# A change to a kernel

A Trainium2 kernel in raw Bass. Each change is traced through the code before it is run; then its result is given, and at the end why.

## The inputs

From the reference program:

~~~python
kernel_name = 'mk_perceiver_d1_seqx_r2_4ba89f'
~~~

The reference program's inputs, by name, type and shape:

~~~text
x: float32 [2, 512, 512]
ctx_1024: float32 [2, 8192, 512]
L0_attn_Wq: float32 [512, 512]
L0_attn_Wkv: float32 [512, 128]
L0_attn_Wo: float32 [512, 512]
L0_attn_norm_w: float32 [512]
L0_attn_norm_b: float32 [512]
L0_attn_out_norm_w: float32 [512]
L0_attn_out_norm_b: float32 [512]
L0_ffn_router_w: float32 [8, 512]
L0_ffn_w_gate: float32 [8, 1024, 512]
L0_ffn_w_up: float32 [8, 1024, 512]
L0_ffn_w_down: float32 [8, 512, 1024]
~~~

## The kernel

This version passes the check below. Parts that the changes do not touch are left out, as marked.

~~~python
from contextlib import ExitStack
import concourse.bass as bass
from concourse import mybir
F32 = mybir.dt.float32
F32R = mybir.dt.float32r
ALU = mybir.AluOpType
ACT = mybir.ActivationFunctionType
AX_X = mybir.AxisListType.X
P = 128
EPS = 1e-5
JITTER = 2.0 * 0.01
LOWEST = -3.0e38
def build(nc, x, ctxN_in, ctxT_in, Wq, Wkv, Wo, norm_w, norm_b, out_norm_w, out_norm_b, routerT, gate_upT, downT, out):
    B, S, D = x.shape
    L = ctxN_in.shape[1]
    E, NF = gate_upT.shape[:2]
    DH = Wkv.shape[1] // 2
    HEADS = Wq.shape[1] // DH
    SCALE = float(DH) ** -0.5
    KD = D // P
    NT = B * S // P
    TB = NT // B
    NC = L // P
    T = B * S
    PAIRS = HEADS // 2
    UNITS = HEADS * TB
    assert B == 2 and D == 512 and S == 512 and DH == 64 and KD == TB and NC % 4 == 0 and NF == 8
# ... lines 28 to 32 left out
    with ExitStack() as top:
        def sem(name):
            return top.enter_context(nc.semaphore(name))
        def sb(scope, name, shape, dt=F32):
            return scope.enter_context(nc.sbuf_tensor(name, shape, dt))
        def split_sb(scope, name, shape):
            return sb(scope, name + "_hi", shape, F32R), sb(scope, name + "_lo", shape, F32R)
        bank = [top.enter_context(nc.psum_tensor(f"bank{i}", [P, 512], F32)) for i in range(8)]
# ... lines 41 to 48 stand in the diff
        x_res = sb(top, "x_res", [P, NT, D])
        xT_hi, xT_lo = split_sb(top, "xT", [P, KD, T])
        xn = sb(top, "xn", [P, TB, D])
        ident = sb(top, "ident", [P, P])
# ... lines 53 to 56 left out
        NORMS = ("a", "b", "b2", "c", "y")
# ... lines 58 to 60 left out
        rstd = {n: sb(top, f"rstd_{n}", [P, NT]) for n in NORMS}
# ... lines 62 to 79 left out
        y_sb = wo_raw
# ... lines 81 to 83 left out
        wq_hi, wq_lo = split_sb(w1, "wq", [P, KD, D])
        wkv_hi, wkv_lo = split_sb(w1, "wkv", [P, KD, 2 * DH])
# ... lines 86 to 91 left out
        nb_row = sb(ab, "nb_row", [P, D])
        ow_row = sb(ab, "ow_row", [P, D])
        ob_row = sb(ab, "ob_row", [P, D])
# ... lines 95 to 105 left out
        q_o = sb(b_, "q_o", [P, PAIRS, 2, S], F32R)
        kT_hi, kT_lo = split_sb(b_, "kT", [P, S])
        vT = activated[:, 0, :]
        vp_hi, vp_lo = split_sb(b_, "vp", [P, TB, 3, DH])
        neg_max = sb(b_, "neg_max", [P, B * UNITS])
        row_sum = sb(b_, "row_sum", [P, B * UNITS])
        row_inv = sb(b_, "row_inv", [P, B * UNITS])
# ... lines 113 to 115 left out
        dnT_hi, dnT_lo = split_sb(c_, "dnT", [P, NF, D])
        hT_hi, hT_lo = split_sb(c_, "hT", [P, NF, T])
# ... lines 118 to 121 left out
        w_loaded, small_loaded = sem("w_loaded"), sem("small_loaded")
        norm_stat = {n: sem(f"norm_{n}_stat") for n in NORMS}
        norm_var = {n: sem(f"norm_{n}_var") for n in NORMS}
# ... lines 125 to 131 stand in the diff
        xT_lo_done = {n: sem(f"xT_{n}_lo") for n in "abc"}
        ctxT_loaded = [sem("ctxT_loaded0"), sem("ctxT_loaded1")]
        ctxN_loaded = [sem("ctxN_loaded0"), sem("ctxN_loaded1")]
        ctxT_hi_done, ctxT_lo_done = sem("ctxT_hi_done"), sem("ctxT_lo_done")
        ctxN_hi_done, ctxN_lo_done = sem("ctxN_hi_done"), sem("ctxN_lo_done")
        x1_done, gelu_done, hid_done = sem("x1_done"), sem("gelu_done"), sem("hid_done")
        hidT_hi_done, hidT_lo_done = sem("hidT_hi_done"), sem("hidT_lo_done")
# ... lines 139 to 145 stand in the diff
        pv_done, oT_hi_done, oT_lo_done = sem("pv_done"), sem("oT_hi_done"), sem("oT_lo_done")
        y_begun, y_done, y_copied, self_added = sem("y_begun"), sem("y_done"), sem("y_copied"), sem("self_added")
        gu_loaded = [sem("gu_loaded0"), sem("gu_loaded1")]
# ... lines 149 to 158 left out
        def f32(ap):
            return ap.bitcast(F32)
        def quarters(b):
# ... lines 162 to 192 stand in the diff
        block = top.enter_context(nc.Block())
        @block.sync
        def _(sp):
# ... lines 196 to 198 left out
            for t in range(TB):
                sp.dma_start(x_res[:, t, :], x_dram[:, t, :]).then_inc(x_loaded[t], 16)
            load_ctx(0, 0)
            sp.dma_start(x_res[:, TB:NT, :], x_dram[:, TB:NT, :]).then_inc(x_rest_loaded, 16)
# ... lines 203 to 206 left out
            for row, w in ((nw_row, norm_w), (nb_row, norm_b), (ow_row, out_norm_w), (ob_row, out_norm_b)):
                sp.dma_start(row[:], w.rearrange("(a d) -> a d", a=1).broadcast_to([P, D])).then_inc(small_loaded, 16)
            sp.dma_start(rw_raw[:], routerT.rearrange("(c p) e -> p c e", p=P)).then_inc(small_loaded, 16)
# ... lines 210 to 220 left out
            def load_down(e, k, first=False):
                if not first:
                    sp.wait_ge(dnT_lo_done, NF * e + 2 * k - 2)
                sp.dma_start(down_raw[:, 2 * (k % 2):2 * (k % 2) + 2, :],
                             downT_pairs[bass.ds(NF // 2 * e + k, 1)].rearrange("a p c d -> p (a c) d")).then_inc(down_loaded[k % 2], 16)
            sp.wait_ge(proj_done, USES * B)
# ... lines 227 to 239 left out
            for t in range(NT):
                sp.wait_ge(combined, NT * (E - 1) + t + 1)
                sp.dma_start(out_dram[:, t, :], x_res[:, t, :]).then_inc(stored, 16)
            sp.wait_ge(stored, 16 * NT)
        @block.gpsimd
        def _(pool):
            nc.gpsimd.memset(ident[:], 0.0).then_inc(const_ready, 1)
# ... lines 247 to 252 left out
            def power(n, g):
                pool.wait_ge(norm_var[n], g + 1)
                tiles = slice(group(n, g).start, group(n, g).stop)
                nc.gpsimd.tensor_tensor(rstd[n][:, tiles], var_eps[n][:, tiles], neg_half[:, 0:len(group(n, g))],
                                        ALU.pow).then_inc(norm_rstd[n], 1)
            def ctx_lo(g, k):
                pool.wait_ge(ctxN_hi_done, g + 1)
                nc.gpsimd.tensor_tensor(ctxN_lo[:, k % 2, :], ctxN_raw[:, (k // 2) % 2, k % 2, :],
                                        f32(ctxN_hi[:, k % 2, :]), ALU.subtract).then_inc(ctxN_lo_done, 1)
            def weight_lo(k):
# ... lines 263 to 265 left out
                nc.gpsimd.tensor_tensor(lo[:, c, :], raw[:, c, :], f32(hi[:, c, :]), ALU.subtract).then_inc(w_lo_done, 1)
                if k == 2 * KD - 1:
                    pool.wait_ge(w_hi_done, 2 * KD + 1)
                    nc.gpsimd.tensor_tensor(wkv_lo[:], wkv_raw[:], f32(wkv_hi[:]), ALU.subtract).then_inc(w_lo_done, 1)
# ... lines 270 to 274 left out
            with pool.Fori(1, NC // 4) as i:
                for k in range(4):
                    ctx_lo(4 * i + k, k)
            for k in range(9):
                ctx_lo(NC + k, k)
                if k == 2:
                    power("b", 0)
                if k == 4:
# ... lines 283 to 290 stand in the diff
            for w in (vp_hi, vp_lo):
# ... lines 292 to 313 stand in the diff
                    pool.wait_ge(inv_done, v + 1)
# ... lines 315 to 328 stand in the diff
        def _(act):
            def xT_hi_tile(n, t, banks):
                act.wait_ge(xn_turned[n], t + 1)
                nc.scalar.activation(xT_hi[:, :, tile_cols(t)], quarters(banks[t % len(banks)]), ACT.Copy).then_inc(xT_hi_done[n], 1)
            for t in range(TB):
                xT_hi_tile("a", t, bank)
            def ctxT_hi_step(g, k, landed, first=False):
# ... lines 336 to 338 left out
                nc.scalar.activation(ctxT_hi[:, k % 2], ctxT_raw[:, (k // 2) % 2, :, tile_cols(k % 2)],
                                     ACT.Copy).then_inc(ctxT_hi_done, 1)
            def gelu_step(g, k, first=False):
                act.wait_ge(x1_done, g + 1)
                if not first:
                    act.wait_ge(hid_done, g - 1)
                nc.scalar.activation(activated[:, k % 2, :], X1[k % 2][:, :], ACT.Gelu_apprx_tanh).then_inc(gelu_done, 1)
            def hid_hi_step(g, k, first=False):
                act.wait_ge(hid_done, g + 1)
                if not first:
                    act.wait_ge(cross_done, g - 1)
                nc.scalar.activation(hidT_hi[:, k % 2, :], hid[:, k % 2, :], ACT.Copy).then_inc(hidT_hi_done, 1)
            def weight_hi(k):
# ... lines 352 to 355 left out
                nc.scalar.activation(hi[:, c, :], raw[:, c, :], ACT.Copy).then_inc(w_hi_done, 1)
                if k == 2 * KD - 1:
                    nc.scalar.activation(wkv_hi[:], wkv_raw[:], ACT.Copy).then_inc(w_hi_done, 1)
# ... lines 359 to 368 left out
            for b in range(B):
                g0 = b * NC
                for k in range(HEAD_STEPS):
                    for t in CTX_TURN[b].get(k, ()):
# ... lines 373 to 376 left out
                with act.Fori(HEAD_STEPS // 4, NC // 4 - 1) as i:
                    for k in range(4):
                        cross_step(4 * i + (g0 + k), k, 16 * i + landed_at(g0 + k + 2))
                for k in range(NC - 4, NC):
                    last = b == B - 1
                    cross_step(g0 + k, k, landed_at(g0 + k + 2), ahead2=not last or k < NC - 2, ahead1=not last or k < NC - 1)
            def guT_hi_step(m, slot, landed, free=None):
                act.wait_ge(gu_loaded[slot], landed)
                if free is not None:
                    act.wait_ge(up_done, free)
# ... lines 387 to 411 stand in the diff
                    act.wait_ge(y_done, TB * b + t + 1)
                    if b == 1:
                        act.wait_ge(self_added, t + 1)
                    nc.scalar.activation(y_sb[:, t, :], Y_OF[b][t][:, :], ACT.Copy).then_inc(y_copied, 1)
            def normalised(n, i, tile, done):
                act.wait_ge(norm_shift[n], 1)
# ... lines 418 to 430 stand in the diff
                        w, i, h = v - SPLIT_LAG, (u - SPLIT_LAG) % TB, (u - SPLIT_LAG) // TB
                        act.wait_ge(prob_turned, w + 1)
                        if HEADS * b + h >= 2:
                            act.wait_ge(pv_done, HEADS * b + h - 1)
                        nc.scalar.activation(probT_hi[:, h % 2, :, tile_cols(i)], quarters(TURN[w % 2]),
                                             ACT.Copy).then_inc(probT_hi_done, 1)
# ... lines 437 to 442 left out
                    t = tile_at(u, (B2_SHIFT_AT, Y_SHIFT_AT)[b] + 1, 1)
                    if t is not None and b == 0:
# ... lines 445 to 451 stand in the diff
                        xT_hi_tile("bc"[b], (TB, 0)[b] + t, NORM_BANKS)
                    p = pair_out(u)
                    if p is not None:
                        act.wait_ge(pv_done, HEADS * b + 2 * p + 2)
                        nc.scalar.activation(q_o[:, p, 0, :], HEAD_OUT[p % 2][:, :], ACT.Copy).then_inc(oT_hi_done, 1)
# ... lines 457 to 460 left out
                    if b == 1 and u == UNITS:
                        nc.scalar.activation(rw[:, :, 0, :], rw_raw[:], ACT.Copy).then_inc(rw_hi_done, 1)
                        for m in range(2):
                            guT_hi_step(m, m, 16)
            def dnT_hi_step(e, c, landed, first):
# ... lines 466 to 468 left out
                nc.scalar.activation(dnT_hi[:, c, :], down_raw[:, c % 4, :], ACT.Copy).then_inc(dnT_hi_done, 1)
# ... lines 470 to 474 left out
            def hT_hi_step(c, s, n, v):
                act.wait_ge(act_done, v + 1)
                nc.scalar.activation(hT_hi[:, c, s * S:(s + 1) * S], hid[:, n % 2, :], ACT.Copy).then_inc(hT_hi_done, 1)
            def expert(e, first, last):
                for n, (c, s) in enumerate(hidden_order(first)):
                    v = 2 * NF * e + n
                    k = n - NF if first else n // 2
# ... lines 482 to 494 stand in the diff
                        nc.scalar.activation(r_exp[:], r_gap[:], ACT.Exp, scale=-1.0).then_inc(route_exp, 1)
            y_copy(1)
# ... lines 497 to 501 left out
        def _(dve):
# ... lines 503 to 505 left out
            def stat_end(n, g):
                tiles = group(n, g)
                dve.wait_ge(norm_stat[n], tiles.start + tiles.stop)
                for t in tiles:
                    V.bn_aggr(mv[n][:, t, :], stats[n][:, t, :]).then_inc(norm_stat[n], 1)
                dve.wait_ge(norm_stat[n], 2 * tiles.stop)
                tiles = slice(tiles.start, tiles.stop)
                V.tensor_scalar_add(var_eps[n][:, tiles], mv[n][:, tiles, 1], EPS).then_inc(norm_var[n], 1)
            def shift_tiles(n, g):
                dve.wait_ge(norm_rstd[n], g + 1)
                tiles = slice(group(n, g).start, group(n, g).stop)
                V.scalar_tensor_tensor(shift[n][:, tiles], mv[n][:, tiles, 0], -1.0, rstd[n][:, tiles],
                                       ALU.mult, ALU.mult).then_inc(norm_shift[n], 1)
            def norm_tile(n, t, done):
                V.tensor_scalar(xn[:, t % TB, :], x_res[:, t, :], mv[n][:, t, 0:1], rstd[n][:, t:t + 1],
                                ALU.subtract, ALU.mult).then_inc(done, 1)
            def xT_lo_tile(n, t, banks):
                dve.wait_ge(xT_hi_done[n], t + 1)
                V.tensor_tensor(xT_lo[:, :, tile_cols(t)], quarters(banks[t % len(banks)]), f32(xT_hi[:, :, tile_cols(t)]),
                                ALU.subtract).then_inc(xT_lo_done[n], 1)
            def b_first(b, t):
                norm_tile("b", TB * b + t, b_plain)
            def b_second_stat(b, t):
                dve.wait_ge(b_plain, TB * b + t + 1)
                stat_tile("b2", xn[:, t, :], TB * b + t)
            def b_scale(t):
                V.scalar_tensor_tensor(xn[:, t, :], xn[:, t, :], mv["b2"][:, t, 0:1], nw_row[:],
                                       ALU.subtract, ALU.mult).then_inc(b_scaled, 1)
            def b_last(t):
                dve.wait_ge(b_scaled, t + 1)
                V.scalar_tensor_tensor(xn[:, t, :], xn[:, t, :], rstd["b2"][:, t:t + 1], nb_row[:],
                                       ALU.mult, ALU.add).then_inc(xn_ready["b"], 1)
# ... lines 538 to 548 left out
            def ctxT_lo_step(g, k):
                dve.wait_ge(ctxT_hi_done, g + 1)
                V.tensor_tensor(ctxT_lo[:, k % 2], ctxT_raw[:, (k // 2) % 2, :, tile_cols(k % 2)], f32(ctxT_hi[:, k % 2]),
                                ALU.subtract).then_inc(ctxT_lo_done, 1)
# ... lines 553 to 557 left out
            def hid_step(g, k, first=False):
# ... lines 559 to 561 left out
                V.tensor_tensor(hid[:, k % 2, :], X1[k % 2][:, :], activated[:, k % 2, :], ALU.mult).then_inc(hid_done, 1)
            def hid_lo_step(g, k):
                dve.wait_ge(hidT_hi_done, g + 1)
                V.tensor_tensor(hidT_lo[:, k % 2, :], hid[:, k % 2, :], f32(hidT_hi[:, k % 2, :]),
                                ALU.subtract).then_inc(hidT_lo_done, 1)
# ... lines 567 to 579 left out
            def b_norm_part(k):
                tiles = range(TB)
                if k == 1:
                    for t in tiles:
                        dve.wait_ge(cross_added, t + 1)
# ... lines 585 to 594 left out
                elif k == 4:
                    dve.wait_ge(small_loaded, 16 * 5)
# ... lines 597 to 614 left out
            for b in range(B):
                g0 = b * NC
                if b == 1:
                    dve.wait_ge(cross_done, NC)
                    for t in range(TB):
                        xt = x_res[:, t, :]
                        V.tensor_tensor(xt, ACC[t][:, :], xt, ALU.add).then_inc(cross_added, 1)
                for k in range(HEAD_STEPS):
                    for t in CTX_TURN[b].get(k, ()):
# ... lines 624 to 626 left out
                with dve.Fori(HEAD_STEPS // 4, NC // 4 - 1) as i:
                    for k in range(4):
                        cross_step(4 * i + (g0 + k), k, 16 * i + landed_at(g0 + k + 1))
                for k in range(NC - 4, NC):
                    last = b == B - 1
                    cross_step(g0 + k, k, landed_at(g0 + k + 1), ahead2=not last or k < NC - 2, ahead1=not last or k < NC - 1)
            def guT_lo_step(m, slot):
                dve.wait_ge(guT_hi_done, m + 1)
                V.tensor_tensor(guT_lo[:, slot], gu_raw[:, slot], f32(guT_hi[:, slot]), ALU.subtract).then_inc(guT_lo_done, 1)
# ... lines 636 to 654 stand in the diff
                    if t == 0:
                        dve.wait_ge(cross_done, B * NC)
                    xt = x_res[:, TB + ADD_ORDER[t], :]
                    V.tensor_tensor(xt, ACC[ADD_ORDER[t]][:, :], xt, ALU.add).then_inc(cross_added, 1)
                t = tile_at(u, B_STAT_AT, 1)
                if t is not None:
                    dve.wait_ge(cross_added, TB + t + 1)
                    stat_tile("b", x_res[:, TB + ADD_ORDER[t], :], TB + ADD_ORDER[t])
                if u == B_STAT_AT + TB:
                    stat_end("b", 1)
                t = tile_at(u, B_FIRST_AT, 1)
                if t is not None:
# ... lines 667 to 670 left out
                t = tile_at(u, B2_STAT_AT, 1)
                if t is not None:
                    b_second_stat(1, t)
                if u == B2_STAT_AT + TB:
# ... lines 675 to 680 stand in the diff
                    dve.wait_ge(y_copied, t + 1)
                    stat_tile("y", y_sb[:, t, :], t)
                if u == Y_STAT_AT + TB:
# ... lines 684 to 694 stand in the diff
                    if t == 0:
                        dve.wait_ge(norm_rstd["c"], 1)
                        dve.wait_ge(xn_turned["b"], NT)
                    norm_tile("c", t, xn_ready["c"])
# ... lines 699 to 705 stand in the diff
                        dve.wait_ge(sim_done, v + 1)
                        V.tensor_reduce(neg_max[:, v:v + 1], SIM[u % 3][:, :], AX_X, ALU.max, negate=True).then_inc(max_done, 1)
# ... lines 708 to 710 left out
                    if 0 <= u - SPLIT_LAG < UNITS:
                        w, i, h = v - SPLIT_LAG, (u - SPLIT_LAG) % TB, (u - SPLIT_LAG) // TB
# ... lines 713 to 719 stand in the diff
                    if t is not None:
                        xT_lo_tile("bc"[b], (TB, 0)[b] + t, NORM_BANKS)
                    p = pair_out(u - 1)
                    if p is not None:
                        dve.wait_ge(oT_hi_done, PAIRS * b + p + 1)
                        V.tensor_tensor(q_o[:, p, 1, :], HEAD_OUT[p % 2][:, :], f32(q_o[:, p, 0, :]),
                                        ALU.subtract).then_inc(oT_lo_done, 1)
                    if b == 0 and u == UNITS:
                        k_lo(1)
                    if b == 1 and u == UNITS:
                        dve.wait_ge(rw_hi_done, 1)
                        V.tensor_tensor(rw[:, :, 1, :], rw_raw[:], f32(rw[:, :, 0, :]), ALU.subtract).then_inc(rw_lo_done, 1)
                        for m in range(2):
                            guT_lo_step(m, m)
# ... lines 734 to 737 left out
            def route_parts():
                step = [0]
                def then(ins):
                    step[0] += 1
                    ins.then_inc(route_step, 1)
                    dve.wait_ge(route_step, step[0])
# ... lines 744 to 778 left out
            def hidden_step(c, s, n, v, first):
# ... lines 780 to 783 left out
                V.tensor_tensor(hid[:, n % 2, :], UP[n % 2][:, :], activated[:, n % 2, :], ALU.mult).then_inc(act_done, 1)
                dve.wait_ge(hT_hi_done, v + 1)
                V.tensor_tensor(hT_lo[:, c, s * S:(s + 1) * S], hid[:, n % 2, :],
                                f32(hT_hi[:, c, s * S:(s + 1) * S]), ALU.subtract).then_inc(hT_lo_done, 1)
            def last_norm_part(n):
                tiles = range(TB, NT)
                if n == 0:
                    for t in tiles:
                        dve.wait_ge(y_copied, t + 1)
                        stat_tile("y", y_sb[:, t % TB, :], t)
                    stat_end("y", 1)
                elif n == 1:
                    for t in tiles:
                        V.scalar_tensor_tensor(y_sb[:, t % TB, :], y_sb[:, t % TB, :], mv["y"][:, t, 0:1], ow_row[:],
                                               ALU.subtract, ALU.mult).then_inc(y_scaled, 1)
                elif n == 2:
# ... lines 800 to 818 stand in the diff
                        norm_tile("c", t, xn_ready["c"])
            def expert(e, first, last):
                for n, (c, s) in enumerate(hidden_order(first)):
                    v = 2 * NF * e + n
                    k = n - NF if first else n // 2
                    if first and n == NORM_TURN:
                        for t in range(TB, NT):
                            xT_lo_tile("c", t, Y_OF[1])
                    if first and n == LOGITS_AT:
# ... lines 828 to 840 stand in the diff
                    elif n % 2 == 1 and not (last and k + 2 >= NF):
                        guT_lo_step(NF * e + (NF + k + 2), k % 2)
# ... lines 843 to 846 left out
                for t in range(NT):
                    dve.wait_ge(down_done, NT * e + (t + 1))
                    xt = x_res[:, t, :]
                    V.scalar_tensor_tensor(xt, DOWN_OUT[t % 2][:, :], expert_w[:, t:t + 1], xt,
                                           ALU.mult, ALU.add).then_inc(combined, 1)
# ... lines 852 to 856 left out
        def _(pe):
            def product(out_ap, pairs, start=True, stop=True):
                n = len(pairs)
                for i, ((l_hi, l_lo), (r_hi, r_lo)) in enumerate(pairs):
                    nc.tensor.matmul(out_ap, l_lo, r_hi, start=start and i == 0, stop=False)
                    nc.tensor.matmul(out_ap, l_hi, r_lo, start=False, stop=False)
                    last = nc.tensor.matmul(out_ap, l_hi, r_hi, start=False, stop=stop and i == n - 1)
                return last
            def turn(dst, src):
                for i in range(4):
                    last = nc.tensor.transpose(dst[:, tile_cols(i)], src[:, tile_cols(i)], ident[:])
                return last
            def xn_turn(n, t, banks):
                pe.wait_ge(xn_ready[n], t + 1)
                if t >= len(banks):
                    pe.wait_ge(xT_lo_done[n], t - len(banks) + 1)
                turn(banks[t % len(banks)], xn[:, t % TB, :]).then_inc(xn_turned[n], 1)
            def xT_cols(c, lo, n):
                return xT_hi[:, c, lo:lo + n], xT_lo[:, c, lo:lo + n]
# ... lines 876 to 879 left out
            def x1_step(b, g, k, first=False):
                pe.wait_ge(ctxT_lo_done, g + 1)
                if not first:
                    pe.wait_ge(hid_done, g - 1)
                product(X1[k % 2][:, :],
                        [((ctxT_hi[:, k % 2, c, :], ctxT_lo[:, k % 2, c, :]), xT_cols(c, b * S, S))
                         for c in range(KD)]).then_inc(x1_done, 1)
            def cross_out(g, k, start, stop):
                pe.wait_ge(hidT_lo_done, g + 1)
                pe.wait_ge(ctxN_lo_done, g + 1)
                for t in range(TB):
                    last = product(ACC[t][:, :],
                                   [((hidT_hi[:, k % 2, tile_cols(t)], hidT_lo[:, k % 2, tile_cols(t)]),
                                     (ctxN_hi[:, k % 2, :], ctxN_lo[:, k % 2, :]))], start=start, stop=stop)
# ... lines 894 to 913 stand in the diff
                    x1_step(b, g + 1, k + 1, first)
                if b == 1 and start:
                    pe.wait_ge(cross_added, TB)
                cross_out(g, k, start, stop)
            x1_step(0, 0, 0, first=True)
            for b in range(B):
                g0 = b * NC
                for k in range(HEAD_STEPS):
                    for t in CTX_TURN[b].get(k, ()):
                        xn_turn("ab"[b], t, TURN)
                    cross_step(b, g0 + k, k, start=(k == 0), first=(b == 0 and k == 0))
                with pe.Fori(HEAD_STEPS // 4, NC // 4 - 1) as i:
                    for k in range(4):
                        cross_step(b, 4 * i + (g0 + k), k)
                for k in range(NC - 4, NC - 1):
                    cross_step(b, g0 + k, k)
                if b == 0:
                    pe.wait_ge(xT_lo_done["a"], NT)
                    cross_step(1, g0 + NC - 1, NC - 1, stop=True)
# ... lines 933 to 941 stand in the diff
                    last = product(Y_OF[b][t][:, :],
                                   [((q_o[:, p, 0, tile_cols(t)], q_o[:, p, 1, tile_cols(t)]), (wo_hi[:, p, :], wo_lo[:, p, :]))
                                    for p in range(PAIRS - 1)], stop=False)
                last.then_inc(y_begun, 1)
            def y_end(b):
                pe.wait_ge(oT_lo_done, PAIRS * (b + 1))
                p = PAIRS - 1
                for t in range(TB):
                    product(Y_OF[b][t][:, :],
                            [((q_o[:, p, 0, tile_cols(t)], q_o[:, p, 1, tile_cols(t)]), (wo_hi[:, p, :], wo_lo[:, p, :]))],
                            start=False).then_inc(y_done, 1)
            pe.wait_ge(pads_zero, 4)
            for b in range(B):
                for u in range(PIPE):
                    v = UNITS * b + u
# ... lines 957 to 969 stand in the diff
                        nc.tensor.matmul(SIM[u % 3][:, :], q, kT_lo[:], start=True, stop=False)
                        nc.tensor.matmul(SIM[u % 3][:, :], q, kT_hi[:], start=False, stop=True).then_inc(sim_done, 1)
                    if u >= OUT_LAG:
                        h, j = (u - OUT_LAG) // TB, (u - OUT_LAG) % TB
                        if j == 0:
                            pe.wait_ge(probT_lo_done, TB * (HEADS * b + h + 1))
                            n = PAIRS * b + h // 2
# ... lines 977 to 979 left out
                        last = product(HEAD_OUT[(h // 2) % 2][:, :],
                                       [((vp_hi[:, j, pad].rearrange("p a d -> p (a d)"),
                                          vp_lo[:, j, pad].rearrange("p a d -> p (a d)")),
                                         (probT_hi[:, h % 2, j, :], probT_lo[:, h % 2, j, :]))],
                                       start=h % 2 == 0 and j == 0, stop=h % 2 == 1 and j == TB - 1)
                        if j == TB - 1:
                            last.then_inc(pv_done, 1)
                    if 0 <= u - TURN_LAG < UNITS:
                        w = v - TURN_LAG
                        pe.wait_ge(prob_done, w + 1)
# ... lines 990 to 1001 stand in the diff
                    if b == 0 and u == UNITS + 3:
                        v_turn(1)
                if b == 0:
                    q_pair(1, 0)
                else:
# ... lines 1007 to 1014 stand in the diff
                    pe.wait_ge(act_done, v - 1)
                for kind, bank_of, done in ((0, GATE, gate_done), (1, UP, up_done)):
                    product(bank_of[n % 2][:, :],
                            [((guT_hi[:, slot, kind, j, :], guT_lo[:, slot, kind, j, :]), xT_cols(j, s * S, S))
                             for j in range(KD)]).then_inc(done, 1)
            def expert(e, first, last):
                for n, (c, s) in enumerate(hidden_order(first)):
                    if first:
                        if n == NORM_TURN:
                            pe.wait_ge(y_copied, NT)
                            for t in range(TB, NT):
                                xn_turn("c", t, Y_OF[1])
                        if n == LOGITS_AT:
                            pe.wait_ge(xT_lo_done["c"], NT)
                            pe.wait_ge(rw_lo_done, 1)
                            for half in range(2):
                                for j in range(KD):
# ... lines 1032 to 1034 left out
                                    last = nc.tensor.matmul(TURN[half][0:2 * E, :], both, x_hi, start=False, stop=(j == KD - 1))
                                last.then_inc(logits_done, 1)
                        if n == LOGITS_AT + 1:
                            pe.wait_ge(logits_copied, 2)
                            for t in range(NT):
                                last = nc.tensor.transpose(TURN[0][:, 2 * E * t:2 * E * (t + 1)], logitT[:, tile_cols(t)],
                                                           ident[0:2 * E, 0:2 * E])
                            last.then_inc(logits_turned, 1)
                        pe.wait_ge(guT_lo_done, n + 1)
                    elif n % 2 == 0:
                        pe.wait_ge(guT_lo_done, NF * e + (NF + c + 1))
                    slot = n % 2 if first else c % 2
                    hidden(e, n, slot, s, first)
                for t in range(NT):
                    if t == 0:
                        pe.wait_ge(dnT_lo_done, NF * e + NF)
                        pe.wait_ge(hT_lo_done, 2 * (NF * e + NF) - 1)
                    if t == TB:
                        pe.wait_ge(hT_lo_done, 2 * (NF * e + NF))
                    if not (first and t < 2):
                        pe.wait_ge(combined, NT * e + (t - 1))
                    product(DOWN_OUT[t % 2][:, :],
                            [((hT_hi[:, c, tile_cols(t)], hT_lo[:, c, tile_cols(t)]), (dnT_hi[:, c, :], dnT_lo[:, c, :]))
                             for c in range(NF)]).then_inc(down_done, 1)
# ... lines 1059 to 1093 left out
~~~

## The check

Each version is built for the chip and then run in the instruction-level simulator with its race detector on. The run must end, and the outputs must be finite and agree with the reference within bounds. A version can fail by a data race, a semaphore race, a deadlock, NaN or inf, wrong values, a read of memory that it has not written, or a refusal by the build. The simulator fills memory that was never written with NaN and refuses most reads of bytes that still belong to an earlier tile.

## Change 1, to the kernel above

~~~diff
--- before.py
+++ after.py
@@ -41,8 +41,8 @@
         TURN = bank[0:2]
         X1, ACC = bank[2:4], bank[4:8]
         SIM, HEAD_OUT = bank[2:4] + bank[6:7], bank[4:6]
-        PROJ_OF = ([bank[0], bank[1], bank[0], bank[7], bank[7], bank[7]],
-                   [bank[7], bank[6], bank[7], bank[6], bank[7], bank[7]])
+        K_BANK, V_BANK = (bank[0], bank[7]), (bank[1], bank[6])
+        Q_BANK = ((bank[2], bank[4], bank[5], bank[7]), (bank[7], bank[4], bank[5], bank[7]))
         NORM_BANKS = bank[7:8]
         Y_OF = (bank[2:4] + bank[0:2], bank[0:2] + bank[6:8])
         GATE, UP, DOWN_OUT = bank[2:4], bank[4:6], bank[6:8]
@@ -125,7 +125,7 @@
         norm_rstd = {n: sem(f"norm_{n}_rstd") for n in NORMS}
         norm_shift = {n: sem(f"norm_{n}_shift") for n in ("b2", "y")}
         b_plain, b_scaled, b_weighted = sem("norm_b_plain"), sem("norm_b_scaled"), sem("norm_b_weighted")
-        y_scaled, y_weighted, y_normed = sem("norm_y_scaled"), sem("norm_y_weighted"), sem("norm_y_done")
+        y_scaled, y_weighted, x_biased = sem("norm_y_scaled"), sem("norm_y_weighted"), sem("x_biased")
         xn_ready = {n: sem(f"xn_{n}_ready") for n in "abc"}
         xn_turned = {n: sem(f"xn_{n}_turned") for n in "abc"}
         xT_hi_done = {n: sem(f"xT_{n}_hi") for n in "abc"}
@@ -139,7 +139,7 @@
         cross_done, cross_added = sem("cross_done"), sem("cross_added")
         w_hi_done, w_lo_done, pads_zero = sem("w_hi_done"), sem("w_lo_done"), sem("pads_zero")
         proj_done, proj_hi_done, proj_lo_done = sem("proj_done"), sem("proj_hi_done"), sem("proj_lo_done")
-        vT_done = sem("vT_done")
+        vT_done, v_turned, v_hi_done, v_lo_done = sem("vT_done"), sem("v_turned"), sem("v_hi_done"), sem("v_lo_done")
         sim_done, max_done, exp_done = sem("sim_done"), sem("max_done"), sem("exp_done")
         inv_done, prob_done = sem("inv_done"), sem("prob_done")
         prob_turned, probT_hi_done, probT_lo_done = sem("prob_turned"), sem("probT_hi_done"), sem("probT_lo_done")
@@ -162,31 +162,34 @@
             return b[:, :].rearrange("p (c q) -> p c q", c=4)
         def tile_cols(t):
             return slice(t * P, (t + 1) * P)
-        USES = 2 + PAIRS
-        LOS = 2 + 1 + 2 * PAIRS
+        USES = 1 + PAIRS
+        LOS = 2 + 2 * PAIRS
+        def split_to(p):
+            return 2 + 2 * (p + 1)
         TURN_LAG, SPLIT_LAG = 5, 4
         OUT_LAG = SPLIT_LAG + TB + 2
         PIPE = UNITS + OUT_LAG
         def pair_out(u):
             w = u - OUT_LAG + 1
             return w // (2 * TB) if w >= 0 and w % (2 * TB) == 2 * TB - 1 else None
-        ADD_AT, B_STAT_AT, B_FIRST_AT, B2_STAT_AT, B2_SHIFT_AT = 0, 1, 8, 9, 16
-        Y_STAT_AT, Y_SHIFT_AT, C_STAT_AT, C_NORM_AT = 0, 7, 12, 25
-        TURN_AT = (21, 27)
-        Q_AT = ({1: 4, 2: 10, 3: 16}, {2: 3, 3: 8})
+        ADD_AT, B_STAT_AT, B_FIRST_AT, B2_STAT_AT, B2_SHIFT_AT, B_BIAS_AT = 0, 1, 7, 8, 15, 19
+        Y_STAT_AT, Y_SHIFT_AT, Y_ADD_AT, C_STAT_AT, C_NORM_AT = 4, 11, 15, 16, 26
+        X_BIAS_AT = 22
+        TURN_AT = (22, 29)
+        Q_AT = {1: 1, 2: 3, 3: 10}
         def tile_at(u, first, every):
             t = (u - first) // every
             return t if u >= first and (u - first) % every == 0 and t < TB else None
-        ADD_ORDER = (2, 3, 0, 1)
-        def q_at(b, u):
-            return [p for p in Q_AT[b] if Q_AT[b][p] == u]
+        ADD_ORDER = (2, 0, 1, 3)
+        def q_at(u):
+            return [p for p in Q_AT if Q_AT[p] == u]
         def group(n, g):
             if n == "a":
                 return (range(0, TB // 2), range(TB // 2, TB), range(TB, NT))[g]
             return range(TB * g, TB * g + TB)
         def hidden_order(e_first):
             return [(c, s) for s in range(2) for c in range(NF)] if e_first else [(c, s) for c in range(NF) for s in range(2)]
-        NORM_TURN, LOGITS_AT, ROUTE_AT = NF - 1, NF, NF + 1
+        NORM_TURN, LOGITS_AT, ROUTE_AT = NF - 2, NF, NF + 1
         CTX_TURN = ({5: (TB, TB + 1), 6: (TB + 2, TB + 3)}, {6: (0, 1), 7: (2, 3)})
         def landed_at(g):
             return 16 * (g // 4 + 1)
@@ -283,8 +286,14 @@
                     power("b2", 0)
                 if k >= 1:
                     weight_lo(k - 1)
+            def x_bias(t):
+                pool.wait_ge(b_plain, t + 1)
+                nc.gpsimd.tensor_tensor(x_res[:, t, :], x_res[:, t, :], ob_row[:], ALU.add).then_inc(x_biased, 1)
+            pool.wait_ge(small_loaded, 16 * 5)
             for k in range(9, 12):
                 ctx_lo(NC + k, k)
+                x_bias(k - 9)
+            x_bias(TB - 1)
             with pool.Fori(NC // 4 + 3, B * NC // 4) as i:
                 for k in range(4):
                     ctx_lo(4 * i + k, k)
@@ -292,22 +301,11 @@
                 for side in (0, 2):
                     nc.gpsimd.memset(f32(w[:, :, side, :]), 0.0).then_inc(pads_zero, 1)
             def b_weight(t):
-                if t == 0:
-                    pool.wait_ge(small_loaded, 16 * 5)
                 pool.wait_ge(b_scaled, TB + t + 1)
                 nc.gpsimd.tensor_tensor(xn[:, t, :], xn[:, t, :], nw_row[:], ALU.mult).then_inc(b_weighted, 1)
-            def b_bias(t):
-                pool.wait_ge(b_weighted, t + 1)
-                nc.gpsimd.tensor_tensor(xn[:, t, :], xn[:, t, :], nb_row[:], ALU.add).then_inc(xn_ready["b"], 1)
             def y_weight(t):
                 pool.wait_ge(y_scaled, t + 1)
                 nc.gpsimd.tensor_tensor(y_sb[:, t, :], y_sb[:, t, :], ow_row[:], ALU.mult).then_inc(y_weighted, 1)
-            def y_bias(t):
-                pool.wait_ge(y_weighted, t + 1)
-                nc.gpsimd.tensor_tensor(y_sb[:, t, :], y_sb[:, t, :], ob_row[:], ALU.add).then_inc(y_normed, 1)
-            def y_add(t):
-                pool.wait_ge(y_normed, t + 1)
-                nc.gpsimd.tensor_tensor(x_res[:, t, :], x_res[:, t, :], y_sb[:, t, :], ALU.add).then_inc(self_added, 1)
             for b in range(B):
                 for u in range(UNITS):
                     v = UNITS * b + u
@@ -315,14 +313,15 @@
                     p = prob[:, v % SLOTS, :]
                     nc.gpsimd.tensor_tensor(p, p, row_inv[:, v:v + 1].broadcast_to([P, S]), ALU.mult).then_inc(prob_done, 1)
                     for n, at in ((("b", B_STAT_AT + TB), ("b2", B2_STAT_AT + TB)),
-                                  (("y", Y_STAT_AT + TB), ("c", C_STAT_AT + 3 * TB - 2)))[b]:
+                                  (("y", Y_STAT_AT + TB), ("c", C_STAT_AT + 2 * TB - 1)))[b]:
                         if u == at:
                             power(n, 1 - b)
-                    for step, first, every in (((b_weight, B2_SHIFT_AT + 1, 2), (b_bias, B2_SHIFT_AT + 2, 2)),
-                                               ((y_weight, Y_SHIFT_AT + 1, 3), (y_bias, Y_SHIFT_AT + 2, 3), (y_add, Y_SHIFT_AT + 3, 3)))[b]:
-                        t = tile_at(u, first, every)
-                        if t is not None:
-                            step(t)
+                    t = tile_at(u, (B2_SHIFT_AT, Y_SHIFT_AT)[b] + 1, 2)
+                    if t is not None:
+                        (b_weight, y_weight)[b](t)
+                    t = tile_at(u, X_BIAS_AT, 2)
+                    if t is not None and b == 1:
+                        x_bias(TB + t)
             power("y", 1)
             power("c", 1)
         @block.scalar
@@ -387,25 +386,25 @@
                 nc.scalar.activation(guT_hi[:, slot], gu_raw[:, slot], ACT.Copy).then_inc(guT_hi_done, 1)
             def k_hi(b):
                 act.wait_ge(proj_done, USES * b + 1)
-                ps = PROJ_OF[b][0]
+                ps = K_BANK[b]
                 nc.scalar.activation(vT[DH:P, :], ps[DH:P, :], ACT.Copy).then_inc(vT_done, 1)
                 for half in (slice(0, DH), slice(DH, P)):
                     nc.scalar.activation(kT_hi[half, :], ps[0:DH, :], ACT.Copy).then_inc(proj_hi_done, 1)
             def v_hi(b):
-                act.wait_ge(proj_done, USES * b + 2)
+                act.wait_ge(v_turned, b + 1)
                 if b == 1:
                     act.wait_ge(pv_done, HEADS)
-                nc.scalar.activation(vp_hi[:, :, 1, :], PROJ_OF[b][1][:, 0:TB * DH].rearrange("p (t d) -> p t d", t=TB),
-                                     ACT.Copy).then_inc(proj_hi_done, 1)
+                nc.scalar.activation(vp_hi[:, :, 1, :], V_BANK[b][:, 0:TB * DH].rearrange("p (t d) -> p t d", t=TB),
+                                     ACT.Copy).then_inc(v_hi_done, 1)
             def q_hi(b, p):
-                act.wait_ge(proj_done, USES * b + 3 + p)
+                act.wait_ge(proj_done, USES * b + 2 + p)
                 if b == 1:
                     if p < PAIRS - 1:
                         act.wait_ge(y_begun, 1)
                     else:
                         act.wait_ge(y_done, TB)
                 for r, half in enumerate((slice(0, DH), slice(DH, P))):
-                    nc.scalar.activation(q_o[half, p, r, :], PROJ_OF[b][2 + p][half, :], ACT.Copy,
+                    nc.scalar.activation(q_o[half, p, r, :], Q_BANK[b][p][half, :], ACT.Copy,
                                          scale=SCALE).then_inc(proj_hi_done, 1)
             def y_copy(b):
                 for t in range(TB):
@@ -418,13 +417,12 @@
                 nc.scalar.activation(tile, tile, ACT.Identity, bias=shift[n][:, i:i + 1],
                                      scale=rstd[n][:, i:i + 1]).then_inc(done, 1)
             k_hi(0)
+            q_hi(0, 0)
             v_hi(0)
-            q_hi(0, 0)
             for b in range(B):
                 if b == 1:
                     q_hi(1, 0)
                     y_copy(0)
-                    q_hi(1, 1)
                 for u in range(PIPE):
                     v = UNITS * b + u
                     if 0 <= u - SPLIT_LAG < UNITS:
@@ -445,7 +443,7 @@
                         normalised("b2", TB + t, xn[:, t, :], b_scaled)
                     elif t is not None:
                         normalised("y", t, y_sb[:, t, :], y_scaled)
-                    for p in q_at(b, u):
+                    for p in q_at(u):
                         q_hi(b, p)
                     t = tile_at(u, TURN_AT[b], 2)
                     if t is not None:
@@ -482,13 +480,13 @@
                     if first and n == NORM_TURN:
                         for t in range(TB, NT):
                             xT_hi_tile("c", t, Y_OF[1])
+                    if first:
+                        guT_hi_step(n + 2, n % 2, 16 * (n // 2 + 2), n + 1)
                     if k >= 0 and (first or n % 2 == 0):
                         dnT_hi_step(e, k, 32 * e + 16 * (k // 4 + 1), first)
                     silu_step(n, v, first and n < 2)
                     hT_hi_step(c, s, n, v)
-                    if first:
-                        guT_hi_step(n + 2, n % 2, 16 * (n // 2 + 2), n + 1)
-                    elif n % 2 == 1 and not (last and k + 2 >= NF):
+                    if not first and n % 2 == 1 and not (last and k + 2 >= NF):
                         guT_hi_step(NF * e + NF + k + 2, k % 2, 64 * e + 16 * (NF // 2 + k // 2 + 2), v + 1)
                     if first and n == ROUTE_AT + 3:
                         act.wait_ge(route_gap, 1)
@@ -636,19 +634,19 @@
             def k_lo(b):
                 dve.wait_ge(proj_hi_done, LOS * b + 2)
                 for half in (slice(0, DH), slice(DH, P)):
-                    V.tensor_tensor(kT_lo[half, :], PROJ_OF[b][0][0:DH, :], f32(kT_hi[0:DH, :]), ALU.subtract).then_inc(proj_lo_done, 1)
+                    V.tensor_tensor(kT_lo[half, :], K_BANK[b][0:DH, :], f32(kT_hi[0:DH, :]), ALU.subtract).then_inc(proj_lo_done, 1)
             def v_lo(b):
-                dve.wait_ge(proj_hi_done, LOS * b + 3)
-                V.tensor_tensor(vp_lo[:, :, 1, :], PROJ_OF[b][1][:, 0:TB * DH].rearrange("p (t d) -> p t d", t=TB),
-                                f32(vp_hi[:, :, 1, :]), ALU.subtract).then_inc(proj_lo_done, 1)
+                dve.wait_ge(v_hi_done, b + 1)
+                V.tensor_tensor(vp_lo[:, :, 1, :], V_BANK[b][:, 0:TB * DH].rearrange("p (t d) -> p t d", t=TB),
+                                f32(vp_hi[:, :, 1, :]), ALU.subtract).then_inc(v_lo_done, 1)
             def q_lo(b, p):
-                dve.wait_ge(proj_hi_done, LOS * b + 3 + 2 * p + 2)
+                dve.wait_ge(proj_hi_done, LOS * b + split_to(p))
                 for r, (own, other) in enumerate(((slice(0, DH), slice(DH, P)), (slice(DH, P), slice(0, DH)))):
-                    V.scalar_tensor_tensor(q_o[other, p, r, :], PROJ_OF[b][2 + p][own, :], SCALE, f32(q_o[own, p, r, :]),
+                    V.scalar_tensor_tensor(q_o[other, p, r, :], Q_BANK[b][p][own, :], SCALE, f32(q_o[own, p, r, :]),
                                            ALU.mult, ALU.subtract).then_inc(proj_lo_done, 1)
             k_lo(0)
+            q_lo(0, 0)
             v_lo(0)
-            q_lo(0, 0)
             def b_behind(u):
                 t = tile_at(u, ADD_AT, 1)
                 if t is not None:
@@ -675,6 +673,10 @@
                     stat_end("b2", 1)
                 if u == B2_SHIFT_AT:
                     shift_tiles("b2", 1)
+                t = tile_at(u, B_BIAS_AT, 2)
+                if t is not None:
+                    dve.wait_ge(b_weighted, t + 1)
+                    V.tensor_tensor(xn[:, t, :], xn[:, t, :], nb_row[:], ALU.add).then_inc(xn_ready["b"], 1)
             def c_behind(u):
                 t = tile_at(u, Y_STAT_AT, 1)
                 if t is not None:
@@ -684,11 +686,16 @@
                     stat_end("y", 0)
                 if u == Y_SHIFT_AT:
                     shift_tiles("y", 0)
-                t = tile_at(u, C_STAT_AT, 3)
+                t = tile_at(u, Y_ADD_AT, 2)
+                if t is not None:
+                    dve.wait_ge(y_weighted, t + 1)
+                    dve.wait_ge(x_biased, t + 1)
+                    V.tensor_tensor(x_res[:, t, :], x_res[:, t, :], y_sb[:, t, :], ALU.add).then_inc(self_added, 1)
+                t = tile_at(u, C_STAT_AT, 2)
                 if t is not None:
                     dve.wait_ge(self_added, t + 1)
                     stat_tile("c", x_res[:, t, :], t)
-                if u == C_STAT_AT + 3 * TB - 2:
+                if u == C_STAT_AT + 2 * TB - 1:
                     stat_end("c", 0)
                 t = tile_at(u, C_NORM_AT, 2)
                 if t is not None:
@@ -699,7 +706,6 @@
             for b in range(B):
                 if b == 1:
                     q_lo(1, 0)
-                    q_lo(1, 1)
                 for u in range(PIPE):
                     v = UNITS * b + u
                     if u < UNITS:
@@ -713,7 +719,7 @@
                         dve.wait_ge(probT_hi_done, w + 1)
                         V.tensor_tensor(probT_lo[:, h % 2, :, tile_cols(i)], quarters(TURN[w % 2]),
                                         f32(probT_hi[:, h % 2, :, tile_cols(i)]), ALU.subtract).then_inc(probT_lo_done, 1)
-                    for p in q_at(b, u):
+                    for p in q_at(u):
                         q_lo(b, p)
                     (b_behind, c_behind)[b](u)
                     t = tile_at(u, TURN_AT[b] + 1, 2)
@@ -800,19 +806,15 @@
                     dve.wait_ge(norm_rstd["y"], 2)
                     for t in tiles:
                         dve.wait_ge(y_scaled, t + 1)
-                        V.scalar_tensor_tensor(y_sb[:, t % TB, :], y_sb[:, t % TB, :], rstd["y"][:, t:t + 1], ob_row[:],
-                                               ALU.mult, ALU.add).then_inc(y_normed, 1)
+                        dve.wait_ge(x_biased, t + 1)
+                        V.scalar_tensor_tensor(x_res[:, t, :], y_sb[:, t % TB, :], rstd["y"][:, t:t + 1], x_res[:, t, :],
+                                               ALU.mult, ALU.add).then_inc(self_added, 1)
                 elif n == 3:
-                    for t in tiles:
-                        dve.wait_ge(y_normed, t + 1)
-                        xt = x_res[:, t, :]
-                        V.tensor_tensor(xt, xt, y_sb[:, t % TB, :], ALU.add).then_inc(self_added, 1)
-                elif n == 4:
                     for t in tiles:
                         dve.wait_ge(self_added, t + 1)
                         stat_tile("c", x_res[:, t, :], t)
                     stat_end("c", 1)
-                elif n == 5:
+                elif n == 4:
                     dve.wait_ge(norm_rstd["c"], 2)
                     dve.wait_ge(xn_turned["c"], TB)
                     for t in tiles:
@@ -828,13 +830,14 @@
                         for half in range(2):
                             dve.wait_ge(logits_done, half + 1)
                             V.tensor_copy(logitT[:, half * S:(half + 1) * S], TURN[half][0:2 * E, :]).then_inc(logits_copied, 1)
+                    if first:
+                        guT_lo_step(n + 2, n % 2)
                     if k >= 0 and (first or n % 2 == 0):
                         dve.wait_ge(dnT_hi_done, NF * e + k + 1)
                         V.tensor_tensor(dnT_lo[:, k, :], down_raw[:, k % 4, :], f32(dnT_hi[:, k, :]),
                                         ALU.subtract).then_inc(dnT_lo_done, 1)
                     hidden_step(c, s, n, v, first and n < 2)
                     if first:
-                        guT_lo_step(n + 2, n % 2)
                         last_norm_part(n)
                         if ROUTE_AT <= n < ROUTE_AT + 5:
                             next(route)
@@ -894,20 +897,23 @@
                 last.then_inc(cross_done, 1)
             def k_and_v(b):
                 pe.wait_ge(xT_lo_done["b"], TB * (b + 1))
-                product(PROJ_OF[b][0][:, :], [((wkv_hi[:, c, :], wkv_lo[:, c, :]), xT_cols(c, b * S, S))
+                product(K_BANK[b][:, :], [((wkv_hi[:, c, :], wkv_lo[:, c, :]), xT_cols(c, b * S, S))
                                               for c in range(KD)]).then_inc(proj_done, 1)
             def v_turn(b):
                 pe.wait_ge(vT_done, b + 1)
                 for t in range(TB):
-                    last = nc.tensor.transpose(PROJ_OF[b][1][:, t * DH:(t + 1) * DH], vT[DH:P, tile_cols(t)], ident[DH:P, DH:P])
-                last.then_inc(proj_done, 1)
+                    last = nc.tensor.transpose(V_BANK[b][:, t * DH:(t + 1) * DH], vT[DH:P, tile_cols(t)], ident[DH:P, DH:P])
+                last.then_inc(v_turned, 1)
             def q_pair(b, p):
-                before = {(0, 0): 2, (1, 0): 2, (1, 1): 3, (1, 2): 5}.get((b, p), 3 + 2 * p)
-                if (b, p) == (0, 1):
-                    pe.wait_ge(cross_added, NT)
-                else:
-                    pe.wait_ge(proj_lo_done, LOS * b + before)
-                product(PROJ_OF[b][2 + p][:, :], [((wq_hi[:, c, tile_cols(p)], wq_lo[:, c, tile_cols(p)]), xT_cols(c, b * S, S))
+                if b == 0 and p == 0:
+                    pe.wait_ge(hid_done, B * NC - 1)
+                elif b == 0:
+                    pe.wait_ge(cross_added, TB + 1 + p)
+                elif p == 0:
+                    pe.wait_ge(proj_lo_done, LOS + split_to(-1))
+                elif p == PAIRS - 1:
+                    pe.wait_ge(proj_lo_done, LOS + split_to(0))
+                product(Q_BANK[b][p][:, :], [((wq_hi[:, c, tile_cols(p)], wq_lo[:, c, tile_cols(p)]), xT_cols(c, b * S, S))
                                                   for c in range(KD)]).then_inc(proj_done, 1)
             def cross_step(b, g, k, ahead1=True, start=False, stop=False, first=False):
                 if ahead1:
@@ -933,9 +939,9 @@
                 else:
                     pe.wait_ge(w_lo_done, 2 * KD + 1)
                     k_and_v(0)
-                    v_turn(0)
                     q_pair(0, 0)
                     cross_step(b, g0 + NC - 1, NC - 1, ahead1=False, stop=True)
+                    v_turn(0)
             def y_begin(b):
                 pe.wait_ge(oT_lo_done, PAIRS * (b + 1) - 1)
                 for t in range(TB):
@@ -957,13 +963,12 @@
                     if u < UNITS:
                         h, i = u // TB, u % TB
                         if u % (2 * TB) == 0:
-                            pe.wait_ge(proj_lo_done, LOS * b + 3 + h + 2)
-                        if b == 1 and u == 0:
-                            pe.wait_ge(y_copied, TB)
-                        if (b, u) == (0, 2):
+                            pe.wait_ge(proj_lo_done, LOS * b + split_to(h // 2))
+                        if b == 1 and u < 3:
+                            pe.wait_ge(y_copied, (1, 2, TB)[u])
+                        if u == 2:
                             pe.wait_ge(cross_added, TB + 1)
-                        if (b, u) == (1, 2):
-                            pe.wait_ge(proj_lo_done, LOS * b + 3 + 4)
+                            pe.wait_ge(v_lo_done, b + 1)
                         if u >= 3:
                             pe.wait_ge(exp_done, v - 2)
                         q = q_o[:, h // 2, h % 2, tile_cols(i)]
@@ -990,12 +995,12 @@
                         if w >= 2:
                             pe.wait_ge(probT_lo_done, w - 1)
                         turn(TURN[w % 2], prob[:, w % SLOTS, :]).then_inc(prob_turned, 1)
-                    t = tile_at(u - 1, TURN_AT[b], 2)
+                    t = tile_at(u, TURN_AT[b], 2)
                     if t is not None:
                         if t == 0:
                             pe.wait_ge(proj_lo_done, LOS * (b + 1))
                         xn_turn("bc"[b], (TB, 0)[b] + t, NORM_BANKS)
-                    for p in q_at(b, u - 1):
+                    for p in q_at(u):
                         q_pair(b, p)
                     if b == 0 and u == UNITS - 1:
                         k_and_v(1)
@@ -1007,8 +1012,6 @@
                     pe.wait_ge(xT_lo_done["c"], TB)
                 y_begin(b)
                 y_end(b)
-                if b == 0:
-                    q_pair(1, 1)
             def hidden(e, n, slot, s, first):
                 v = 2 * NF * e + n
                 if not (first and n < 2):
~~~

### Trace

1. The hunks, in order.
 - Bank maps: `PROJ_OF` becomes `K_BANK` (0, 7), `V_BANK` (1, 6) and `Q_BANK` ((2,4,5,7), (7,4,5,7)).
 - Semaphores: `y_normed` goes; `x_biased`, `v_turned`, `v_hi_done`, `v_lo_done` come.
 - Constants: `USES` 5, `LOS` 10, `split_to(p)`, the `_AT` schedule, `Q_AT = {1: 1, 2: 3, 3: 10}`, `ADD_ORDER = (2, 0, 1, 3)`, `NORM_TURN` 6.
 - GpSimd: `x_bias` is added; `b_bias`, `y_bias`, `y_add` are removed.
 - ScalarE: `k_hi`, `q_hi`, `v_hi` get new order, banks and counts; `q_hi(1, 1)` leaves the head of batch 1; `guT_hi_step` moves up.
 - VectorE: `k_lo`, `q_lo`, `v_lo` likewise; bias and self adds enter `b_behind` and `c_behind`; `last_norm_part` shrinks; `guT_lo_step` moves up.
 - TensorE: `v_turn(0)` is later; `q_pair` has new waits; the loop has new waits at u = 0, 1, 2; the turn and query slots move from u-1 to u.

2. Projection counts. `proj_done` now counts one K and four query products per batch, so `USES = 1 + PAIRS` = 5. Query p is count `USES * b + 2 + p`: 2, 3, 4, 5 for batch 0. `proj_hi_done` and `proj_lo_done` get 2 from K and 2 from each query, total 10 = `LOS`. `split_to(0)` = 4, `split_to(1)` = 6, `split_to(3)` = 10. For batch 1, K gives 12 = `LOS + split_to(-1)`. The counts agree.

3. Does `q_pair(0, 0)` overwrite a live X1 bank 2? It waits `hid_done >= B * NC - 1`, which covers the even step g = 2NC-2, the last user of `X1[0]`. `hid_step` reads both X1 and `activated`, so the gelu read is behind it too. Step 2NC-1 uses bank 3. SIM[0] is bank 2 again at u = 0, behind `pe.wait_ge(proj_lo_done, LOS * b + split_to(h // 2))`, value 4, which includes `q_lo(0, 0)`. Ordered.

4. V bank 1 in batch 0. `k_and_v(0)` waits `xT_lo_done["b"]` at 4, so readers of the earlier turns have finished. `v_turn(0)` waits `vT_done >= 1`. Writing vT reuses `activated[:, 0, :]`; the preceding `cross_out(2NC-2)` waited `hidT_lo_done >= 2NC-1`, so its reader is past. The next bank-1 writer is the probability turn at u = 6; `v_lo_done >= 1` was awaited at u = 2. It closes there.

5. `x_bias` on tiles 0 to 3: it waits `b_plain >= t + 1`, the last norm "b" read of `x_res[:, t, :]`, and `small_loaded >= 80` covers `ob_row`. GpSimd operands are in SBUF. Sound for the lines printed; the self add in `c_behind` waits `x_biased`.

6. Batch 0 query banks against ACC. ACC is banks 4 to 7. With `ADD_ORDER = (2, 0, 1, 3)` the adds release banks 6, 4, 5, 7 in that order. `cross_added` stands at TB = 4 after batch 0's own adds. `tile_at(u, ADD_AT, 1)` with `ADD_AT` = 0 puts one add at each of u = 0, 1, 2, 3, bringing 5, 6, 7, 8. SIM[2] (bank 6) at u = 2 needs `TB + 1` = 5, correct. `q_pair(0, 1)` in bank 4 needs `cross_added >= TB + 1 + p` = 6, which is the right count for bank 4. Query 2 needs 7 and query 3 needs 8. No bank race follows.

7. Can those waits be met in queue order? `Q_AT` puts query 1 at u = 1 on all three engines. The VectorE text in iteration u is: the max of SIM, the split part, then `for p in q_at(u): q_lo(b, p)`, then `(b_behind, c_behind)[b](u)`. The add of iteration u is therefore behind the `q_lo` of iteration u.
 - u = 0: no query; `b_behind(0)` adds ACC[2]; `cross_added` = 5.
 - u = 1: the max waits `sim_done >= 2`, which TensorE supplies before its query slot. Then `q_lo(0, 1)` waits `proj_hi_done >= split_to(1)` = 6. Present value: 2 from K and 2 from query 0, so 4.

8. Who brings `proj_hi_done` to 6? `q_hi(0, 1)` on ScalarE, which waits `proj_done >= 2 + 1` = 3. `proj_done` is 2 after K and query 0; V no longer increments it. The third increment is `q_pair(0, 1)` on TensorE at u = 1, which first waits `cross_added >= 6`. The only increment from 5 to 6 printed is the add in `b_behind(1)`, behind the blocked `q_lo(0, 1)` on VectorE. The Trainium skill's PSUM page describes the VectorE queue as strict FIFO, and a wait in the stream holds what follows. The cycle is VectorE `q_lo(0, 1)` → ScalarE `q_hi(0, 1)` → TensorE `q_pair(0, 1)` → VectorE `b_behind(1)`.

9. Is there an escape? The body of `b_behind` up to the add is printed; no other `cross_added` increment for batch 1's accumulators exists in it. Lines 708 to 710 are left out, but they stand before the split part, and every ACC add appears in printed code. In the old schedule query 1 was at u = 4, after all four adds, and waited NT = 8, which was reached at u = 3. Query 2 at u = 3 needs 7, reached at u = 2, and query 3 at u = 10 needs 8; only query 1 is one iteration too early.

10. Remaining places. Batch 1 query 1 needs no add: its bank 4 is HEAD_OUT[0], and `y_end(0)` before it waited `oT_lo_done >= PAIRS`. SIM in batch 1 reuses Y banks 2 and 3 with `y_copied` 1 and 2, and bank 6 at u = 2 with `v_lo_done >= 2`. Moving `guT_hi_step` ahead of `silu_step` waits `up_done >= n + 1`, which TensorE supplies from earlier state: `hidden` at n needs `act_done >= n - 1`, and the `guT_lo_done >= n + 1` awaited before it comes from `guT_lo_step` of iteration n - 2. These do not come before the stall.

11. Weighing: the cycle at batch 0, u = 1 holds on every schedule, since all three waits have fixed counts and fixed queue positions. No unordered access was found ahead of it. The forecast is that the run stops with VectorE, ScalarE and TensorE waiting on one another.

Verdict before the run: it deadlocks (chance of passing: 4 in 100).

### Result

The version deadlocked.

~~~text
DeadlockException: Deadlock detected!
simulate(): machine quiescent with 65 timeline(s) still parked — deadlock:
  core 0 I-101: parked on SemWait { wait: SyncWait { sync_type: semaphore, id: 161, ant_name: Some("proj_done"), wait_mode: sem_ge_imm, wait_value: Some(10), wait_reg: None }, receive_overhead_ns: 0 }
  core 0 I-2406: parked on SemWait { wait: SyncWait { sync_type: semaphore, id: 162, ant_name: Some("proj_hi_done"), wait_mode: sem_ge_imm, wait_value: Some(6), wait_reg: None }, receive_overhead_ns: 7 }
  core 0 I-416: parked on SemWait { wait: SyncWait { sync_type: semaphore, id: 171, ant_name: Some("inv_done"), wait_mode: sem_ge_imm, wait_value: Some(2), wait_reg: None }, receive_overhead_ns: 35 }
[cut]
~~~

## Trying a fix

Step 8 found it: `proj_hi_done` 6 is VectorE's `q_lo(0, 1)`; `inv_done` 2 is GpSimd at v = 1, and `proj_done` 10 is SyncE's `USES * B`, both starved behind it. Query 1 needs a slot after `b_behind(1)`; u = 2 supplies it on all three engines.

~~~diff
--- before.py
+++ after.py
@@ -177,5 +177,5 @@
         X_BIAS_AT = 22
         TURN_AT = (22, 29)
-        Q_AT = {1: 1, 2: 3, 3: 10}
+        Q_AT = {1: 2, 2: 3, 3: 10}
         def tile_at(u, first, every):
             t = (u - first) // every
~~~

At u = 2 the add that brings `cross_added` to 6 is already ahead of `q_lo(0, 1)` on VectorE. Query 2 at u = 3 needs 7, given at u = 2. No count changes, and query 1 is first used at u = 8, while bank 4 is next written at u = 10; batch 1 has the same room. The remaining risk is a fault later in the large change, in its norm schedule or left-out waits, that the stall hid. Chance of passing: 83 in 100.

The patched version passed the check.

The pass confirms that moving query 1 to u = 2 removes the stall and that no second fault lay behind it in the simulator; the patched version was not run on a chip. It cures the fault and puts query 1 one iteration later than change 1 did, in both batches, though by step 10 batch 1's query 1 waits for no add. That the `inv_done` 2 wait starves behind `q_lo(0, 1)` rests on left-out lines, since no printed line increments `inv_done`.

## Why change 1 failed

The rule comes from the code: no engine's in-order stream may wait for something that, through the other engines, only a later line of that stream supplies. Before the change, `Q_AT` put batch 0's query 1 at u = 4 on ScalarE and VectorE and, through `q_at(b, u - 1)`, at u = 5 on TensorE, after all four adds of `b_behind`. A chip would hang too, since the cycle lies in the program's waits and the PSUM page calls the VectorE queue strict FIFO.

The trace in hindsight. Steps 6 to 8 decided it, by counting each wait at its iteration and following it across the three engines; they hold. Step 9 rested partly on left-out lines, assuming that they hold no add; the result agrees with that, and its remark that only query 1 is one iteration too early is borne out by the patched version. Its old slot of u = 4 is true of ScalarE and VectorE only, which does not touch the forecast. Steps 3 to 5 and 10 closed bank and buffer doubts. By the code, the accesses of step 3 up to query 0, the V product's turn in step 4 and the `x_bias` calls of step 5 come ahead of the stall. The bank-1 turn at u = 6, the self add in `c_behind` and the places of step 10 lie behind it, untested by the first run; the patched version keeps those waits and bank maps and ran clean in the simulator.

To carry over. When work is moved earlier in an interleaved software pipeline, recount each wait at its new iteration, and check whether the increment it needs, through the other engines, comes from a line placed later in the same engine's stream, in that iteration or a later one.
